# Retiming of the attention phase: look-ahead depth, start of the context division, and the delays between its deferred steps

A Trainium2 kernel in raw Bass, reviewed for correctness before it was run.

## The reference

~~~python
import numpy as np
import jax
import jax.numpy as jnp
def _softmax(x, axis=-1):
    return jax.nn.softmax(x, axis=axis)
def _gelu(x):
    return jax.nn.gelu(x, approximate=True)
def _silu(x):
    return jax.nn.silu(x)
def _sigmoid(x):
    return jax.nn.sigmoid(x)
def _layernorm(x, axis=-1, eps=1e-05):
    m = jnp.mean(x, axis=axis, keepdims=True)
    v = jnp.var(x, axis=axis, keepdims=True)
    return (x - m) / jnp.sqrt(v + eps)
def _scatter_add(tgt, idx, src, axis=0):
    return tgt.at[idx].add(src)
def _segment_sum(src, seg, n):
    return jax.ops.segment_sum(src, seg, n)
kernel_name = 'mk_seq_preln_d1_jaxref_r4_43890f'
def setup_inputs(seed: int=0):
    np.random.seed(seed)
    _w = jnp.asarray
    def _L0_attn_setup():
        import jax, jax.numpy as jnp
        import numpy as np
        HEADS = 32
        key = jax.random.key(seed)
        ks = jax.random.split(key, 5)
        H = 1024
        B, S = (2, 512)
        w_scale = 1.0 / np.sqrt(H)
        return {'x': jax.random.normal(ks[0], (B, S, H), dtype=jnp.float32), 'attn_qkvw': jax.random.normal(ks[1], (H, 3 * H), dtype=jnp.float32) * w_scale, 'attn_qkvb': jax.random.normal(ks[2], (3 * H,), dtype=jnp.float32) * 0.02, 'attn_ow': jax.random.normal(ks[3], (H, H), dtype=jnp.float32) * w_scale, 'attn_ob': jax.random.normal(ks[4], (H,), dtype=jnp.float32) * 0.02}
    _L0_attn_in = _L0_attn_setup()
    def _L0_ffn_setup():
        import jax, jax.numpy as jnp
        import numpy as np
        D = 1024
        F = 2752
        B, S = (4, 512)
        key = jax.random.key(seed)
        k_x, k_g, k_u, k_d = jax.random.split(key, 4)
        scale = 0.02
        return {'x': jax.random.normal(k_x, (B, S, D), dtype=jnp.float32), 'W_gate': jax.random.normal(k_g, (F, D), dtype=jnp.float32) * scale, 'W_up': jax.random.normal(k_u, (F, D), dtype=jnp.float32) * scale, 'W_down': jax.random.normal(k_d, (D, F), dtype=jnp.float32) * scale}
    _L0_ffn_in = _L0_ffn_setup()
    _d = {'L0_attn_x': _L0_attn_in['x'], 'L0_attn_attn_qkvw': _L0_attn_in['attn_qkvw'], 'L0_attn_attn_qkvb': _L0_attn_in['attn_qkvb'], 'L0_attn_attn_ow': _L0_attn_in['attn_ow'], 'L0_attn_attn_ob': _L0_attn_in['attn_ob'], 'L0_ffn_W_gate': _L0_ffn_in['W_gate'], 'L0_ffn_W_up': _L0_ffn_in['W_up'], 'L0_ffn_W_down': _L0_ffn_in['W_down']}
    _x0 = _d['L0_attn_x']
    _d['L0_attn_x'] = jax.random.normal(jax.random.fold_in(jax.random.key(seed), 1), (2, 1024, 1024), dtype=_x0.dtype)
    del _x0
    return _d
def reference(L0_attn_x, L0_attn_attn_qkvw, L0_attn_attn_qkvb, L0_attn_attn_ow, L0_attn_attn_ob, L0_ffn_W_gate, L0_ffn_W_up, L0_ffn_W_down):
    def _L0_attn_ref(x, attn_qkvw, attn_qkvb, attn_ow, attn_ob):
        import jax, jax.numpy as jnp
        import numpy as np
        HEADS = 32
        B, S, H = x.shape
        hd = H // HEADS
        scale = 1.0 / np.sqrt(hd)
        qkv = x @ attn_qkvw + attn_qkvb
        qkv = qkv.reshape(B, S, 3, HEADS, hd)
        q = jnp.transpose(qkv[:, :, 0], (0, 2, 1, 3))
        k = jnp.transpose(qkv[:, :, 1], (0, 2, 1, 3))
        v = jnp.transpose(qkv[:, :, 2], (0, 2, 1, 3))
        scores = jnp.einsum('bhqd,bhkd->bhqk', q, k) * scale
        probs = jax.nn.softmax(scores, axis=-1)
        ctx = jnp.einsum('bhqk,bhkd->bhqd', probs, v)
        ctx = jnp.transpose(ctx, (0, 2, 1, 3)).reshape(B, S, H)
        return ctx @ attn_ow + attn_ob
    def _L0_ffn_ref(x, W_gate, W_up, W_down):
        import jax, jax.numpy as jnp
        import numpy as np
        D = 1024
        F = 2752
        B, S = (4, 512)
        out_shape = x.shape[:-1] + (W_down.shape[0],)
        xt = x.reshape(-1, x.shape[-1])
        up = xt @ W_up.T
        gate = jax.nn.silu(xt @ W_gate.T)
        y = gate * up @ W_down.T
        return y.reshape(out_shape)
    x = L0_attn_x
    x = x + _L0_attn_ref(_layernorm(x, axis=-1), L0_attn_attn_qkvw, L0_attn_attn_qkvb, L0_attn_attn_ow, L0_attn_attn_ob)
    x = x + _L0_ffn_ref(_layernorm(x, axis=-1), L0_ffn_W_gate, L0_ffn_W_up, L0_ffn_W_down)
    return x
_drawn_inputs = setup_inputs
def setup_inputs(seed=0):
    import zlib
    import numpy as np
    out = dict(_drawn_inputs(seed))
    spreads = {}
    factors = {'L0_attn_attn_qkvb': 2.756, 'L0_attn_attn_ob': 2.815}
    for name, (base, spread) in spreads.items():
        noise = np.random.default_rng([zlib.crc32(name.encode()), seed]).standard_normal(out[name].shape)
        drawn = base * np.exp(spread * noise) if base else spread * noise
        out[name] = jnp.asarray(drawn.astype(out[name].dtype))
    for name, factor in factors.items():
        out[name] = (out[name] * factor).astype(out[name].dtype)
    return out
~~~

## The kernel before

This version passed the check below.

~~~python
import concourse.bass as bass
from concourse import mybir
from contextlib import ExitStack
B, S, H, HEADS, HD, F = 2, 1024, 1024, 32, 32, 2752
P = 128
KT = H // P
TT = S // P
NF = (F + P - 1) // P
FL = F - (NF - 1) * P
GH = 8
NG = HEADS // GH
VW = 66
NPU = 5
LAG = 3
DIVIDE = 425
AHEAD = 12
EPS = 1e-5
SCALE = HD ** -0.5
def program(nc, x, wqkv, bqk, bv, wo, bo, wg, wu, wd, ident, out):
    f32, f32r = mybir.dt.float32, mybir.dt.float32r
    ALU, ACT, AX = mybir.AluOpType, mybir.ActivationFunctionType, mybir.AxisListType
    queues = {"pe": [], "act": [], "dve": [], "pool": [], "sp": []}
    ctx = ExitStack()
    class Sem:
        def __init__(self, name):
            self.sem, self.n = ctx.enter_context(nc.semaphore(name)), 0
    sems = {}
    def sem(name):
        if name not in sems:
            sems[name] = Sem(name)
        return sems[name]
    def do(eng, fn, s=None, by=1):
        if s is None:
            queues[eng].append(fn)
            return None
        c = sem(s)
        queues[eng].append(lambda e: fn(e).then_inc(c.sem, by))
        c.n += by
        return (s, c.n)
    waited = {}
    def wait(eng, *values):
        for v in values:
            if v is None or waited.get((eng, v[0]), 0) >= v[1]:
                continue
            waited[eng, v[0]] = v[1]
            c, n = sems[v[0]].sem, v[1]
            queues[eng].append(lambda e, c=c, n=n: e.wait_ge(c, n))
    def dma(dst, src, s, eng="sp"):
        dst, src = (a.bitcast(f32) if a.dtype == f32r else a for a in (dst, src))
        return do(eng, lambda e: e.dma_start(dst, src), s, 16)
    def last(*names):
        return [(k, sems[k].n) for k in names if k in sems and sems[k].n]
    class Phase:
        def __init__(self):
            self.stack = ExitStack()
        def sb(self, name, shape, dt=f32):
            return self.stack.enter_context(nc.sbuf_tensor(name, shape, dt))
    with ctx:
        ps = [ctx.enter_context(nc.psum_tensor(f"ps{i}", [P, 512], f32)) for i in range(8)]
        keep = Phase()
        ctx.enter_context(keep.stack)
        idt = keep.sb("idt", [P, P])
        bqk_c = keep.sb("bqk_c", [P, 2 * KT])
        bv_b = keep.sb("bv_b", [P, H])
        mv = keep.sb("mv", [P, TT, 2])
        st6 = keep.sb("st6", [P, TT, 12])
        rs = keep.sb("rs", [P, 5, TT])
        xh = keep.sb("xh", [P, KT, S], f32r)
        xl = keep.sb("xl", [P, KT, S], f32r)
        mx = keep.sb("mx", [P, 2, TT, 2])
        mm = keep.sb("mm", [P, 2, TT])
        zt = [keep.sb(f"zt{i}", [P, HD]) for i in range(2)]
        zone = -(-nc.sbuf_base // 32) * 32
        def at(name, kb, shape, dt=f32):
            return nc.alloc_sbuf_tensor_at(name, shape, dt, offset=zone + int(1024 * kb))
        wh = at("wh", 0, [P, 2, KT, 256], f32r)
        wl = at("wl", 16, [P, 2, KT, 256], f32r)
        wraw = at("wraw", 32, [P, KT, 256])
        stg = [at(f"stg{i}", 40 + 4 * i, [P, 2, 512], f32r) for i in range(2)]
        qst = [at(f"qst{i}", 48 + 8 * i, [98, S], f32r) for i in range(3)]
        kst = [at(f"kst{i}", 52 + 8 * i, [98, S], f32r) for i in range(3)]
        pu = [at(f"pu{i}", 72 + 4 * i, [P, 512]) for i in range(NPU)]
        pl = [at(f"pl{i}", 72 + 4 * i, [P, 512], f32r) for i in range(NPU)]
        ph = [at(f"ph{i}", 74 + 4 * i, [P, 512], f32r) for i in range(NPU)]
        uu = [at(f"uu{i}", 92 + 4 * i, [65, S]) for i in range(2)]
        vtmp = [at(f"vtmp{i}", 100 + i, [P, 256]) for i in range(2)]
        mh = at("mh", 102, [TT, 2, P], f32r)
        ml = at("ml", 103, [TT, 2, P], f32r)
        vt = [at(f"vt{i}", (104, 120.5)[i], [P, TT, GH, VW], f32r) for i in range(2)]
        ln_x = [at(f"ln_x{i}", 80 + 4 * i, [P, H]) for i in range(4)]
        ln_n = [at(f"ln_n{i}", 40 + 4 * i, [P, H]) for i in range(2)]
        oh = [at(f"oh{i}", (0, 8, 80, 88)[i], [P, KT, 256], f32r) for i in range(4)]
        ol = [at(f"ol{i}", (16, 24, 96, 104)[i], [P, KT, 256], f32r) for i in range(4)]
        oraw = at("oraw", 32, [P, KT, 256])
        ca2, cb2, cr2 = ([at(f"{n}{i}", (40, 112)[i] + k, [P, 512]) for i in range(2)] for n, k in (("ca", 0), ("cb", 2), ("cr", 4)))
        y = at("y", 48, [P, TT, H])
        nn = [at(f"nn{i}", (112, 116, 120, 124, 128, 132, 32, 36)[i], [P, H]) for i in range(TT)]
        bo_b = at("bo_b", 132, [P, H])
        gh = [at(f"gh{i}", 8 * i, [P, KT, P], f32r) for i in range(3)]
        gl = [at(f"gl{i}", 8 * i + 4, [P, KT, P], f32r) for i in range(3)]
        graw = [at(f"graw{i}", 24 + 4 * i, [P, KT, P]) for i in range(2)]
        draw = at("draw", 32, [P, H])
        sg = [at(f"sg{i}", 40 + 2 * i, [P, 512]) for i in range(2)]
        hf = [at(f"hf{i}", 44 + 2 * i, [P, 512]) for i in range(2)]
        hh = [at(f"hh{i}", (96, 104, 80, 88)[i], [P, S], f32r) for i in range(4)]
        hl = [at(f"hl{i}", (100, 108, 84, 92)[i], [P, S], f32r) for i in range(4)]
        dh = [at(f"dh{i}", 112 + 8 * i, [P, H], f32r) for i in range(3)]
        dl = [at(f"dl{i}", 116 + 8 * i, [P, H], f32r) for i in range(3)]
        q_d = nc.dram_tensor("q_d", (B, HEADS, 96, S), f32, kind="Internal").ap()
        k_d = nc.dram_tensor("k_d", (B, HEADS, 96, S), f32, kind="Internal").ap()
        c_d = nc.dram_tensor("c_d", (B, 2, H, S), f32, kind="Internal").ap()
        z_d = nc.dram_tensor("z_d", (B, HEADS, S), f32, kind="Internal").ap()
        r_d = nc.dram_tensor("r_d", (B, HEADS, S), f32, kind="Internal").ap()
        dma(idt[:, :], ident, "d_const")
        dma(bqk_c[:, :], bqk, "d_const")
        const = dma(bv_b[:, :], bv.partition_broadcast(P), "d_const")
        def mm3(dst, ah, al, bh, bl, n, i, tag=None):
            for j, (l, r) in enumerate(((ah, bh), (al, bh), (ah, bl))):
                last = i == n - 1 and j == 2
                t = do("pe", lambda e, l=l, r=r, j=j, last=last: e.matmul(dst, l, r, start=(i == 0 and j == 0), stop=last),
                       tag if last else None)
            return t
        def normalise(tiles, src, dst, ready, free):
            a0, a1 = tiles[0], tiles[-1] + 1
            for t in tiles:
                wait("dve", *ready[t])
                for j in range(2):
                    a = do("dve", lambda e, t=t, j=j: e.bn_stats(st6[:, t, 6 * j:6 * j + 6], src(t)[:, 512 * j:512 * j + 512]), "v_st")
            wait("dve", a)
            for t in tiles:
                a = do("dve", lambda e, t=t: e.bn_aggr(mv[:, t, :], st6[:, t, :]), "v_st")
            wait("dve", a)
            v, s, r, u, q = (rs[:, i, a0:a1] for i in range(5))
            a = do("dve", lambda e: e.tensor_scalar(v, mv[:, a0:a1, 1], EPS, None, ALU.add), "v_var")
            wait("act", a)
            b = do("act", lambda e: e.activation(s, v, ACT.Sqrt), "a_sd")
            wait("dve", b)
            c = do("dve", lambda e: e.reciprocal(r, s), "v_st")
            wait("dve", c)
            c = do("dve", lambda e: e.tensor_tensor(u, r, r, ALU.mult), "v_st")
            wait("dve", c)
            c = do("dve", lambda e: e.tensor_tensor(u, u, v, ALU.mult), "v_st")
            wait("dve", c)
            c = do("dve", lambda e: e.tensor_scalar(u, u, -0.5, 1.5, ALU.mult, ALU.add), "v_st")
            wait("dve", c)
            c = do("dve", lambda e: e.tensor_tensor(q, r, u, ALU.mult), "v_st")
            wait("dve", c)
            done = {}
            for t in tiles:
                wait("dve", *free(t))
                done[t] = do("dve", lambda e, t=t: e.tensor_scalar(dst(t)[:, :], src(t), mv[:, t, 0:1], rs[:, 4, t:t + 1],
                                                                   ALU.subtract, ALU.mult), "v_n")
            return done
        def transposed(t, src, ready, bank_free, x_free):
            for g in range(2):
                n = 2 * (t % 2) + g
                bk = ps[n]
                wait("pe", ready, const, bank_free[n])
                for k in range(4):
                    a = do("pe", lambda e, k=k, g=g, bk=bk: e.transpose(
                        bk[:, P * k:P * k + P], src[:, P * (4 * g + k):P * (4 * g + k) + P], idt[:, :]), "p_tr" if k == 3 else None)
                wait("act", a, *x_free)
                pv = bk[:, :].rearrange("p (k c) -> p k c", k=4)
                oh_, ol_ = (z[:, 4 * g:4 * g + 4, P * t:P * t + P] for z in (xh, xl))
                c = do("act", lambda e, o=oh_, pv=pv: e.activation(o, pv, ACT.Copy), "a_xh")
                wait("dve", c, *x_free)
                bank_free[n] = c = do("dve", lambda e, o=ol_, o2=oh_, pv=pv: e.tensor_tensor(o, pv, o2, ALU.subtract), "v_xl")
            return a, c
        def first_norm(b):
            mem = last("p_y")
            loads, tr, nd = {}, {}, {}
            def load(t):
                wait("sp", *mem, nd.get(t - 4))
                loads[t] = dma(ln_x[t % 4][:, :], x[b, P * t:P * t + P, :], f"d_x{t}")
            for t in range(4):
                load(t)
            yield
            small = last("a_sg", "v_h", "a_hh", "v_hl")
            xfree = last("p_g")
            bank_free = {n: None for n in range(4)}
            for t0 in range(0, TT, 2):
                tiles = [t0, t0 + 1]
                nd.update(normalise(tiles, lambda t: ln_x[t % 4][:, :], lambda t: ln_n[t % 2], {t: [loads[t]] for t in tiles},
                                    lambda t: [tr.get(t - 2)] + small))
                if t0 == 0:
                    yield
                    wait("pe", *small)
                for t in tiles:
                    if t + 4 < TT:
                        load(t + 4)
                    tr[t], c = transposed(t, ln_n[t % 2], nd[t], bank_free, xfree)
                    yield c
        def attention(b, norm):
            deferred = []
            def defer(units, fn):
                deferred.append([units, fn])
            def due():
                for d in deferred:
                    d[0] -= 1
                for d in [d for d in deferred if d[0] <= 0]:
                    deferred.remove(d)
                    d[1]()
            def settled(ready, key):
                while key not in ready:
                    due()
                return ready[key]
            weights_free = last("p_g", "v_gl", "a_gh", "g_dl")
            units = [(g, what) for g in range(NG) for what in (2, 0, 1)]
            w_ready, w_done = {}, {}
            raw_free = [None]
            def load_unit(i):
                g, what = units[i]
                slot = i % 2
                if i:
                    settled(w_ready, i - 1)
                wait("sp", raw_free[0], *weights_free)
                d = dma(wraw[:, :, :], wqkv[what, g], "d_w")
                def part(n):
                    z = slice(2 * n, 2 * n + 2)
                    wait("pool", d, w_done.get(i - 2), *weights_free)
                    a = do("pool", lambda e: e.tensor_scalar(wh[:, slot, z], wraw[:, z, :], 1.0, 0.0, ALU.mult, ALU.add), "g_wh")
                    def low():
                        wait("dve", a, w_done.get(i - 2))
                        b = do("dve", lambda e: e.tensor_tensor(wl[:, slot, z], wraw[:, z, :], wh[:, slot, z], ALU.subtract), "v_wl")
                        if n == 3:
                            raw_free[0] = w_ready[i] = b
                    defer(2, low)
                for n in range(4):
                    defer(5 + n, lambda n=n: part(n))
            nload = [0]
            def loaded(i):
                while nload[0] <= min(i, len(units) - 1):
                    load_unit(nload[0])
                    nload[0] += 1
            bank_free, nbank = {0: None, 1: None}, [0]
            stg_free, nstg = [None, None], [0]
            qk_ready = {}
            v_ready = {}
            v_free = {}
            def bg_bank():
                n = nbank[0] % 2
                nbank[0] += 1
                return n, ps[6 + n]
            def v_group(g):
                i = 3 * g
                loaded(i + 1)
                vv = vt[g % 2]
                wait("pe", settled(w_ready, i))
                for t in range(TT):
                    nb, bgb = bg_bank()
                    wait("pe", settled(bank_free, nb), x_ready.get(t))
                    for k in range(KT):
                        z = slice(P * t, P * t + P)
                        a = mm3(bgb[:, 0:256], xh[:, k, z], xl[:, k, z], wh[:, i % 2, k, :], wl[:, i % 2, k, :], KT, k, "p_v")
                        yield 1.5
                    evacuate_v(g, t, a, nb, bgb)
                w_done[i] = a
                loaded(i + 2)
            vtmp_free, nv = [None, None], [0]
            def evacuate_v(g, t, a, nb, bgb):
                n = nv[0] % 2
                nv[0] += 1
                src = vtmp[n][:, :].rearrange("p (h d) -> p h d", d=HD)
                hi, lo = vt[g % 2][:, t, :, 0:HD], vt[g % 2][:, t, :, HD:2 * HD]
                bank_free.pop(nb, None)
                def biased():
                    wait("dve", a, vtmp_free[n], const, *tail_free)
                    bank_free[nb] = c = do("dve", lambda e: e.tensor_tensor(
                        vtmp[n][:, :], bgb[:, 0:256], bv_b[:, 256 * g:256 * g + 256], ALU.add), "v_v")
                    defer(1, lambda: high(c))
                def high(c):
                    wait("act", c, v_free.get(g - 2), *tail_free)
                    c = do("act", lambda e: e.activation(hi, src, ACT.Copy), "a_vh")
                    defer(1, lambda: low(c))
                def low(c):
                    wait("dve", c, v_free.get(g - 2))
                    vtmp_free[n] = c = do("dve", lambda e: e.tensor_tensor(lo, src, hi, ALU.subtract), "v_vl")
                    if t == TT - 1:
                        v_ready[g] = c
                defer(1, biased)
            def qk_chunk(c, what):
                i = 3 * (c // 2) + 1 + what
                loaded(i)
                wait("pe", settled(w_ready, i))
                cols = slice(P * (c % 2), P * (c % 2) + P)
                for half in range(2):
                    z = slice(512 * half, 512 * half + 512)
                    nb, bgb = bg_bank()
                    wait("pe", settled(bank_free, nb))
                    for k in range(KT):
                        a = mm3(bgb[:, :], wh[:, i % 2, k, cols], wl[:, i % 2, k, cols], xh[:, k, z], xl[:, k, z], KT, k, "p_qk")
                        yield 3
                    evacuate_qk(c, what, half, a, nb, bgb)
                if c % 2:
                    w_done[i] = a
                    loaded(i + 2)
            def evacuate_qk(c, what, half, a, nb, bgb):
                z = slice(512 * half, 512 * half + 512)
                sl = nstg[0] % 2
                nstg[0] += 1
                bias = bqk_c[:, KT * what + c:KT * what + c + 1]
                bank_free.pop(nb, None)
                def high():
                    wait("act", a, stg_free[sl], const, *last("p_tr"))
                    d = do("act", lambda e: e.activation(stg[sl][:, 0, :], bgb[:, :], ACT.Identity, bias=bias), "a_qh")
                    defer(1, lambda: low(d))
                def low(d):
                    wait("dve", d, stg_free[sl])
                    bank_free[nb] = d = do("dve", lambda e: e.scalar_tensor_tensor(
                        stg[sl][:, 1, :], bgb[:, :], bias, stg[sl][:, 0, :], ALU.add, ALU.subtract), "v_ql")
                    wait("sp", d)
                    dst, three = (q_d, (0, 0, 1)) if what == 0 else (k_d, (0, 1, 0))
                    for r, part in enumerate(three):
                        for h in range(4 * c, 4 * c + 4):
                            o = HD * (h - 4 * c)
                            d = dma(dst[b, h, HD * r:HD * r + HD, z], stg[sl][o:o + HD, part, :], f"d_stg{sl}")
                    stg_free[sl] = d
                    qk_ready.setdefault(c, []).append(d)
                defer(1, high)
            def background():
                for c in range(1, KT):
                    if c % 2 == 0:
                        yield from v_group(c // 2)
                    yield from qk_chunk(c, 0)
                    yield from qk_chunk(c, 1)
            st_done, stack_ready, m_ready = {}, {}, {}
            st_free, a_free, pv_free = [None] * 2, [None] * 2, [None] * 2
            p_free = [None] * NPU
            u_free = [None] * 2
            seen = {"a": 0, "st": 0}
            ones = []
            def load_stack(j):
                if j >= HEADS:
                    return
                while len(qk_ready.get(j // 4, ())) < 4:
                    due()
                wait("sp", *qk_ready[j // 4], st_done.get(j - 3))
                dma(qst[j % 3][0:96, :], q_d[b, j], f"d_st{j % 3}")
                stack_ready[j] = dma(kst[j % 3][0:96, :], k_d[b, j], f"d_st{j % 3}")
            def scores(j, t, half):
                wait("pe", stack_ready[j])
                if True:
                    n = seen["a"] % 2
                    seen["a"] += 1
                    bk = ps[2 + n]
                    wait("pe", a_free[n])
                    a = do("pe", lambda e, half=half, bk=bk: e.matmul(
                        bk[:, :], qst[j % 3][0:96, P * t:P * t + P], kst[j % 3][0:96, 512 * half:512 * half + 512],
                        start=True, stop=True), "p_a")
                    wait("dve", a)
                    a_free[n] = do("dve", lambda e, half=half, bk=bk: e.reduce_max(mx[:, j % 2, t, half:half + 1], bk[:, :], AX.X), "v_mx")
                if t == TT - 1 and half == 1:
                    wait("dve", a_free[0], a_free[1])
                    a = do("dve", lambda e: e.reduce_max(mm[:, j % 2, :], mx[:, j % 2, :, :], AX.X), "v_mm")
                    defer(2, lambda: maximum_to_rows(j, a))
            def maximum_to_rows(j, a):
                n = seen["a"] % 2
                seen["a"] += 1
                bk = ps[2 + n]
                wait("pe", a, a_free[n])
                a = do("pe", lambda e: e.transpose(bk[0:TT, 0:P], mm[:, j % 2, :], idt[:, :]), "p_m")
                def split():
                    wait("dve", a, m_ready.get(j - 2))
                    c = do("dve", lambda e: e.tensor_copy(mh[:, j % 2, :], bk[0:TT, 0:P]), "v_mh")
                    wait("dve", c)
                    a_free[n] = c = do("dve", lambda e: e.tensor_tensor(ml[:, j % 2, :], bk[0:TT, 0:P], mh[:, j % 2, :], ALU.subtract), "v_ml")
                    wait("sp", c)
                    dma(qst[j % 3][96:97, :], mh[:, j % 2, :], f"d_m{j % 2}")
                    m_ready[j] = dma(qst[j % 3][97:98, :], ml[:, j % 2, :], f"d_m{j % 2}")
                defer(1, split)
            pend = []
            def probs(j, t, half):
                if t == 0:
                    wait("pe", settled(m_ready, j), *ones)
                if True:
                    n = seen["st"]
                    seen["st"] += 1
                    bk, sl = ps[n % 2], n % NPU
                    wait("pe", st_free[n % 2])
                    a = do("pe", lambda e, half=half, bk=bk: e.matmul(
                        bk[:, :], kst[j % 3][:, P * t:P * t + P], qst[j % 3][:, 512 * half:512 * half + 512],
                        start=True, stop=True), "p_st")
                    st_done[j] = a
                    wait("act", a, p_free[sl])
                    e1 = do("act", lambda e, sl=sl, bk=bk: e.activation(pu[sl][:, :], bk[:, :], ACT.Exp, scale=SCALE), "a_p")
                    st_free[n % 2] = e2 = do("act", lambda e, sl=sl, bk=bk: e.activation(ph[sl][:, :], bk[:, :], ACT.Exp, scale=SCALE), "a_ph")
                    rest.append((j, t, half, sl, n, e2))
            rest = []
            def remainder(j, t, half, sl, n, e2):
                if True:
                    eng = "pool" if n % 16 in POOL_PL else "dve"
                    wait(eng, e2, p_free[sl])
                    d = do(eng, lambda e, sl=sl: e.tensor_tensor(pl[sl][:, :], pu[sl][:, :], ph[sl][:, :], ALU.subtract),
                           "g_pl" if eng == "pool" else "v_pl")
                    pend.append((j, t, half, sl, e2, d))
            def context(j, t, half, sl, ready_h, ready_l):
                g = j // GH
                bk = ps[4 + half]
                vv = vt[g % 2][:, t, j % GH, 0:65]
                if t == 0:
                    wait("pe", pv_free[half], settled(v_ready, g))
                wait("pe", ready_h)
                do("pe", lambda e: e.matmul(bk[0:65, :], vv, ph[sl][:, :], start=(t == 0), stop=False))
                wait("pe", ready_l)
                a = do("pe", lambda e: e.matmul(bk[0:65, :], vv, pl[sl][:, :], start=False, stop=(t == TT - 1)), "p_pv")
                p_free[sl] = a
                if t == TT - 1:
                    if j % GH == GH - 1:
                        v_free[g] = a
                    n = j % 2
                    def evacuate():
                        wait("act", a, u_free[n])
                        pv_free[half] = c = do("act", lambda e: e.activation(
                            uu[n][:, 512 * half:512 * half + 512], bk[0:65, :], ACT.Copy), "a_u")
                        if half == 1:
                            wait("sp", c)
                            dma(c_d[b, 0, HD * j:HD * j + HD, :], uu[n][0:HD, :], f"d_u{n}")
                            dma(c_d[b, 1, HD * j:HD * j + HD, :], uu[n][HD:2 * HD, :], f"d_u{n}")
                            u_free[n] = dma(z_d[b, j:j + 1, :], uu[n][64:65, :], f"d_u{n}")
                            if j % 4 == 3:
                                sums.append((j // 4, u_free[0], u_free[1]))
                    defer(1, evacuate)
            sums, inverse_ready, c_ready = [], {}, {}
            zt_free, c_free = [None, None], [None, None]
            wo_free, wo_ready = [None], {}
            def inverse(c, *stored):
                n = c % 2
                flat = lambda d: d[b, 4 * c:4 * c + 4, :].rearrange("h (a n) -> (h a) n", n=HD)
                wait("sp", *stored, zt_free[n])
                d = dma(zt[n][:, :], flat(z_d), f"d_z{n}")
                def divide():
                    wait("dve", d)
                    a = do("dve", lambda e: e.reciprocal(zt[n][:, :], zt[n][:, :]), "v_r")
                    wait("sp", a)
                    zt_free[n] = inverse_ready[c] = dma(flat(r_d), zt[n][:, :], f"d_r{n}")
                defer(3, divide)
            def divided(c, half, eng, n=0):
                settled(inverse_ready, c)
                ca, cb, cr = ca2[n], cb2[n], cr2[n]
                z, q = slice(P * c, P * c + P), slice(512 * half, 512 * half + 512)
                wait("sp", c_free[n], inverse_ready[c], *last("d_stg0", "d_stg1", "d_u0", "d_u1"), *(last("p_pv", "v_vl") if n else []))
                dma(ca[:, :], c_d[b, 0, z, q], f"d_c{n}")
                dma(cb[:, :], c_d[b, 1, z, q], f"d_c{n}")
                for i in range(4):
                    d = dma(cr[HD * i:HD * i + HD, :], r_d[b, 4 * c + i, q].partition_broadcast(HD), f"d_c{n}")
                taken = last("p_qk", "p_v")
                def work():
                    wait(eng, d)
                    a = do(eng, lambda e: e.tensor_tensor(ca[:, :], ca[:, :], cb[:, :], ALU.add), "g_c")
                    wait(eng, a)
                    a = do(eng, lambda e: e.tensor_tensor(ca[:, :], ca[:, :], cr[:, :], ALU.mult), "g_c")
                    defer(2, lambda: high(a))
                def high(a):
                    wait("act", a, *taken)
                    a = do("act", lambda e: e.activation(xh[:, c, q], ca[:, :], ACT.Copy), "a_ch")
                    defer(1, lambda: low(a))
                def low(a):
                    wait("dve", a, *taken)
                    c_free[n] = c_ready[c, half] = do("dve", lambda e: e.tensor_tensor(
                        xl[:, c, q], ca[:, :], xh[:, c, q], ALU.subtract), "v_cl")
                defer(3, work)
            def load_wo(i, eng, *free):
                wait("sp", wo_free[0], *free)
                d = dma(oraw[:, :, :], wo[i], "d_o")
                def part(n):
                    z = slice(2 * n, 2 * n + 2)
                    wait(eng, d, *free)
                    if eng == "pool":
                        a = do("pool", lambda e: e.tensor_scalar(oh[i][:, z], oraw[:, z, :], 1.0, 0.0, ALU.mult, ALU.add), "g_oh")
                    else:
                        a = do("act", lambda e: e.activation(oh[i][:, z], oraw[:, z, :], ACT.Copy), "a_oh")
                    def low():
                        wait("dve", a, *free)
                        o = do("dve", lambda e: e.tensor_tensor(ol[i][:, z], oraw[:, z, :], oh[i][:, z], ALU.subtract), "v_ol")
                        if n == 3:
                            wo_free[0] = wo_ready[i] = o
                    defer(2, low)
                for n in range(4):
                    defer(5 + n, lambda n=n: part(n))
            def run(gen):
                for _ in gen:
                    due()
            x_ready = {}
            loaded(0)
            tail_free = last("p_y", "v_y")
            wait("pe", *tail_free)
            first_v = v_group(0)
            for t in range(TT):
                x_ready[t] = next(norm)
                for _ in range(KT if t else 0):
                    next(first_v, None)
                    due()
            run(first_v)
            wait("pe", *last("v_xl"))
            run(qk_chunk(0, 0))
            run(qk_chunk(0, 1))
            while len(qk_ready.get(0, ())) < 4:
                due()
            mem = last("d_out", "v_y", "p_y", "v_n")
            wait("dve", *mem)
            for i in range(3):
                ones.append(do("dve", lambda e, i=i: e.memset(kst[i][96:98, :].bitcast(f32), -1.0), "v_one"))
            for i in range(2):
                ones.append(do("dve", lambda e, i=i: e.memset(vt[i][:, :, :, 64:65].bitcast(f32), 1.0), "v_one"))
            wait("sp", *mem)
            wait("act", *mem)
            wait("pool", *mem)
            wait("pe", *last("v_xl"))
            load_stack(0)
            load_stack(1)
            marks = [(0, 96), (48, 288), (80, 384), (112, 576), (144, 672), (176, 864), (208, 960)]
            def target(s):
                for (s0, w0), (s1, w1) in zip(marks, marks[1:]):
                    if s <= s1:
                        return w0 + (w1 - w0) * (s - s0) / (s1 - s0)
                return 1e9
            bg, spent = background(), 0
            def fill(s):
                nonlocal spent
                while spent < target(s) + 4:
                    w = next(bg, None)
                    if w is None:
                        break
                    spent += w
            for i in range(2 * AHEAD):
                scores(i // 16, i // 2 % TT, i % 2)
                due()
                while spent < 4 * (i + 1):
                    spent += next(bg)
            for u in range(2 * HEADS * TT):
                j, t, half = u // 16, u // 2 % TT, u % 2
                if u % 16 == 0:
                    load_stack(j + 2)
                if sums and u % 4 == 2:
                    inverse(*sums.pop(0))
                if u >= DIVIDE and (u - DIVIDE) % 6 == 0 and (u - DIVIDE) // 6 < 14:
                    n = (u - DIVIDE) // 6
                    divided(n // 2, n % 2, "pool")
                if u in (DIVIDE, DIVIDE + 30):
                    load_wo(int(u > DIVIDE), "pool", *last("p_qk", "p_v", "v_wl"))
                probs(j, t, half)
                if len(rest) > 1:
                    remainder(*rest.pop(0))
                n = u + 2 * AHEAD
                if n < 2 * HEADS * TT:
                    scores(n // 16, n // 2 % TT, n % 2)
                due()
                if len(pend) > LAG:
                    context(*pend.pop(0))
                fill((u + 1) / 2)
            while rest:
                remainder(*rest.pop(0))
            while pend:
                context(*pend.pop(0))
                due()
            while deferred:
                due()
            inverse(*sums.pop(0))
            for half in range(2):
                divided(KT - 1, half, "dve", half)
            for half in range(2):
                settled(c_ready, (KT - 1, half))
            return c_ready, wo_ready, load_wo, settled
        def project(b, gone, c_ready, wo_ready, load_wo, settled):
            wait("sp", *gone)
            settled(wo_ready, 1)
            load_wo(2, "act", *gone)
            xd = [dma(y[:, t, :], x[b, P * t:P * t + P, :], f"d_x{t}") for t in range(TT)]
            bod = dma(bo_b[:, :], bo.partition_broadcast(P), "d_bo")
            settled(wo_ready, 2)
            load_wo(3, "act", *gone)
            settled(wo_ready, 3)
            ybo = []
            for t in range(TT):
                wait("pool", xd[t], bod)
                ybo.append(do("pool", lambda e, t=t: e.tensor_tensor(y[:, t, :], y[:, t, :], bo_b[:, :], ALU.add), "g_y"))
            bank_free = [None] * 8
            wait("pe", *last("a_ph", "a_p", "v_mx", "v_ml", "a_u", "v_v", "v_ql"))
            yd, nd, half_done = {}, {}, {}
            for half in range(2):
                for ts in ((0, 1, 2, 3), (4, 5, 6, 7)):
                    for cs in (range(KT - 1), (KT - 1,)):
                        for t in ts:
                            bk = ps[t]
                            q = slice(P * t, P * t + P)
                            wait("pe", bank_free[t], wo_ready[2 * half], wo_ready[2 * half + 1])
                            for c in cs:
                                wait("pe", c_ready[c, t // 4])
                                for n in range(2):
                                    z = slice(256 * n, 256 * n + 256)
                                    for j, (l, r) in enumerate(((xh, oh), (xl, oh), (xh, ol))):
                                        end = c == KT - 1 and j == 2
                                        a = do("pe", lambda e, l=l, r=r, c=c, n=n, j=j, end=end, q=q, z=z, bk=bk, half=half: e.matmul(
                                            bk[:, z], l[:, c, q], r[2 * half + n][:, c, :], start=(c == 0 and j == 0 and n == 0),
                                            stop=end, skip_group_check=True), "p_o" if end and n == 1 else None)
                            if c == KT - 1:
                                wait("dve", a, ybo[t])
                                z = slice(512 * half, 512 * half + 512)
                                bank_free[t] = yd[t, half] = do("dve", lambda e, t=t, z=z, bk=bk: e.tensor_tensor(
                                    y[:, t, z], bk[:, :], y[:, t, z], ALU.add), "v_y")
                                if half == 1 and t % 2 == 1:
                                    tiles = [t - 1, t]
                                    nd.update(normalise(tiles, lambda t: y[:, t, :], lambda t: nn[t],
                                                        {t: [yd[t, 0], yd[t, 1]] for t in tiles}, lambda t: last("g_y", "v_ol")))
                half_done[half] = a
            return nd, half_done, bank_free
        def ffn(b, nd, half_done, o_free, before_last):
            width = [P] * (NF - 1) + [FL]
            graw_free, gready, gfree = [None] * 2, {}, {}
            draw_free, dready, dfree = [None], {}, {}
            def load_gu(i):
                if i >= 2 * NF:
                    return
                f, w = divmod(i, 2)[0], width[i // 2]
                src = (wg, wu)[i % 2]
                r, sl = graw[i % 2], i % 3
                wait("sp", graw_free[i % 2], half_done[0])
                a = dma(r[:, :, :], src[f], f"d_g{i % 2}")
                wait("act", a, gfree.get(i - 3), half_done[0])
                a = do("act", lambda e: e.activation(gh[sl][:, :, :], r[:, :, :], ACT.Copy), "a_gh")
                wait("dve", a, gfree.get(i - 3))
                graw_free[i % 2] = gready[i] = do("dve", lambda e: e.tensor_tensor(gl[sl][:, :, :], r[:, :, :], gh[sl][:, :, :], ALU.subtract), "v_gl")
            def load_d(f):
                if f >= NF:
                    return
                sl, w = f % 3, width[f]
                wait("sp", draw_free[0], *n_gone)
                a = dma(draw[0:w, :], wd[P * f:P * f + w, :], "d_d")
                wait("pool", a, dfree.get(f - 3))
                a = do("pool", lambda e: e.tensor_scalar(dh[sl][0:w, :], draw[0:w, :], 1.0, 0.0, ALU.mult, ALU.add), "g_dh")
                wait("pool", a)
                draw_free[0] = dready[f] = do("pool", lambda e: e.tensor_tensor(dl[sl][0:w, :], draw[0:w, :], dh[sl][0:w, :], ALU.subtract), "g_dl")
            hready, hfree = {}, {}
            sg_free, hf_free = [None] * 2, [None] * 2
            ny = [0]
            ysum = {}
            def gate_up(f):
                w = width[f]
                for what in range(2):
                    i = 2 * f + what
                    wait("pe", gready[i])
                    for half in range(2):
                        z = slice(512 * half, 512 * half + 512)
                        bk = ps[2 * what + half]
                        wait("pe", gfree_b[2 * what + half])
                        if f == 0:
                            wait("pe", *x_ready[4 * half:4 * half + 4])
                        for k in range(KT):
                            a = mm3(bk[0:w, :], gh[i % 3][:, k, 0:w], gl[i % 3][:, k, 0:w], xh[:, k, z], xl[:, k, z], KT, k, "p_g")
                        if what == 0:
                            wait("act", a, sg_free[half])
                            gfree_b[half] = sgd[half] = do("act", lambda e, half=half, bk=bk: e.activation(
                                sg[half][0:w, :], bk[0:w, :], ACT.Silu), "a_sg")
                        else:
                            wait("dve", a, sgd[half], hf_free[half])
                            gfree_b[2 + half] = sg_free[half] = c = do("dve", lambda e, half=half, bk=bk: e.tensor_tensor(
                                hf[half][0:w, :], bk[0:w, :], sg[half][0:w, :], ALU.mult), "v_h")
                            wait("act", c, hfree.get(f - 4))
                            c = do("act", lambda e, half=half, z=z: e.activation(hh[f % 4][0:w, z], hf[half][0:w, :], ACT.Copy), "a_hh")
                            wait("dve", c, hfree.get(f - 4))
                            hf_free[half] = c = do("dve", lambda e, half=half, z=z: e.tensor_tensor(
                                hl[f % 4][0:w, z], hf[half][0:w, :], hh[f % 4][0:w, z], ALU.subtract), "v_hl")
                            hready.setdefault(f, []).append(c)
                    gfree[i] = a
            def down(fs):
                for t in range(TT):
                    for half in range(2):
                        n = ny[0] % 4
                        ny[0] += 1
                        bk = ps[4 + n]
                        z = slice(512 * half, 512 * half + 512)
                        q = slice(P * t, P * t + P)
                        wait("pe", yfree[n])
                        for i, f in enumerate(fs):
                            w = width[f]
                            wait("pe", *hready[f], dready[f])
                            a = mm3(bk[:, :], hh[f % 4][0:w, q], hl[f % 4][0:w, q], dh[f % 3][0:w, z], dl[f % 3][0:w, z], len(fs), i, "p_y")
                        wait("dve", a, ysum.get((t, half)))
                        ysum[t, half] = yfree[n] = do("dve", lambda e, t=t, z=z, bk=bk: e.tensor_tensor(y[:, t, z], bk[:, :], y[:, t, z], ALU.add), "v_y")
                    if fs[-1] == NF - 1:
                        wait("sp", yfree[n], ysum[t, 0])
                        dma(out[b, P * t:P * t + P, :], y[:, t, :], "d_out")
                for f in fs:
                    hfree[f] = dfree[f] = a
            sgd = [None] * 2
            groups = [[f, f + 1] for f in range(0, NF, 2)]
            for i in range(3):
                load_gu(i)
            bank_free = dict(enumerate(o_free[:4]))
            x_ready = []
            for t in range(TT):
                x_ready.append(transposed(t, nn[t], nd[t], bank_free, [half_done[1]])[1])
            gfree_b = [bank_free[n] for n in range(4)]
            yfree = o_free[4:]
            n_gone = last("p_tr")
            load_d(0)
            load_d(1)
            todo = []
            for f in range(NF):
                gate_up(f)
                if f == NF - 1:
                    before_last()
                load_gu(2 * f + 3)
                load_gu(2 * f + 4)
                if todo and f % 2 == 0:
                    fs = todo.pop(0)
                    down(fs)
                    if f == NF - 2:
                        before_last()
                    load_d(fs[-1] + 1)
                    load_d(fs[-1] + 2)
                if f % 2 == 1:
                    todo.append(groups[f // 2])
            for fs in todo:
                down(fs)
        norm = first_norm(0)
        next(norm)
        next(norm)
        for b in range(B):
            got = attention(b, norm)
            gone = last("p_pv", "p_st", "p_a", "p_m", "a_u", "a_p", "a_ph", "v_pl", "g_pl", "v_mx", "v_mm", "v_ml", "d_m0", "d_m1", "d_u0", "d_u1",
                        "v_vl", "d_st0", "d_st1", "d_st2")
            nd, half_done, o_free = project(b, gone, *got)
            norm = first_norm(b + 1) if b + 1 < B else iter(())
            ffn(b, nd, half_done, o_free, lambda: next(norm, None))
        wait("sp", *last(*sems))
        block = ctx.enter_context(nc.Block())
        def play(name):
            def body(e):
                for fn in queues[name]:
                    fn(e)
            return body
        block.tensor(play("pe"))
        block.scalar(play("act"))
        block.vector(play("dve"))
        block.gpsimd(play("pool"))
        block.sync(play("sp"))
POOL_PL = (1, 4, 7, 10, 13)
def kernel(L0_attn_x, L0_attn_attn_qkvw, L0_attn_attn_qkvb, L0_attn_attn_ow, L0_attn_attn_ob,
           L0_ffn_W_gate, L0_ffn_W_up, L0_ffn_W_down):
    import numpy as np
    import concourse.bacc as bacc
    from concourse.bass_utils import run_bass_kernel_spmd
    c = np.ascontiguousarray
    qkvb = np.asarray(L0_attn_attn_qkvb)
    def rows_first(w):
        pad = np.zeros((NF * P, H), w.dtype)
        pad[:F] = w
        return c(pad.reshape(NF, P, KT, P).transpose(0, 3, 2, 1))
    arrays = {
        "x": c(np.asarray(L0_attn_x)),
        "wqkv": c(np.asarray(L0_attn_attn_qkvw).reshape(KT, P, 3, NG, 256).transpose(2, 3, 1, 0, 4)),
        "bqk": c(qkvb[:2 * H].reshape(2 * KT, P).T),
        "bv": c(qkvb[2 * H:]),
        "wo": c(np.asarray(L0_attn_attn_ow).reshape(KT, P, 4, 256).transpose(2, 1, 0, 3)),
        "bo": c(np.asarray(L0_attn_attn_ob)),
        "wg": rows_first(np.asarray(L0_ffn_W_gate)),
        "wu": rows_first(np.asarray(L0_ffn_W_up)),
        "wd": c(np.asarray(L0_ffn_W_down).T),
        "ident": np.eye(P, dtype=np.float32),
    }
    nc = bacc.Bacc("TRN2", target_bir_lowering=False, num_devices=1)
    args = [nc.dram_tensor(f"in_{n}", a.shape, mybir.dt.from_np(a.dtype), kind="ExternalInput").ap() for n, a in arrays.items()]
    args.append(nc.dram_tensor("out_0", (B, S, H), mybir.dt.float32, kind="ExternalOutput").ap())
    program(nc, *args)
    r = run_bass_kernel_spmd(nc, [{f"in_{n}": a for n, a in arrays.items()}], core_ids=[0])
    return r.results[0]["out_0"]
~~~

## The change

The change retunes the software pipeline of the attention phase so that no in-order engine queue stalls on a producer that is still running. Scores run 11 tiles ahead instead of 12. The row-maximum split and the context evacuation are queued at once instead of one unit later. The reciprocal and the steps of the context division get longer delays so that their DMAs have landed when the engines reach them, and the division starts five units earlier to make up for it. Leftover `if True:` blocks are flattened.

~~~diff
--- before.py
+++ after.py
@@ -11,10 +11,10 @@
 NG = HEADS // GH
 VW = 66
 NPU = 5
 LAG = 3
-DIVIDE = 425
-AHEAD = 12
+DIVIDE = 420
+AHEAD = 11
 EPS = 1e-5
 SCALE = HD ** -0.5
 def program(nc, x, wqkv, bqk, bv, wo, bo, wg, wu, wd, ident, out):
     f32, f32r = mybir.dt.float32, mybir.dt.float32r
@@ -338,18 +338,17 @@
                 dma(qst[j % 3][0:96, :], q_d[b, j], f"d_st{j % 3}")
                 stack_ready[j] = dma(kst[j % 3][0:96, :], k_d[b, j], f"d_st{j % 3}")
             def scores(j, t, half):
                 wait("pe", stack_ready[j])
-                if True:
-                    n = seen["a"] % 2
-                    seen["a"] += 1
-                    bk = ps[2 + n]
-                    wait("pe", a_free[n])
-                    a = do("pe", lambda e, half=half, bk=bk: e.matmul(
-                        bk[:, :], qst[j % 3][0:96, P * t:P * t + P], kst[j % 3][0:96, 512 * half:512 * half + 512],
-                        start=True, stop=True), "p_a")
-                    wait("dve", a)
-                    a_free[n] = do("dve", lambda e, half=half, bk=bk: e.reduce_max(mx[:, j % 2, t, half:half + 1], bk[:, :], AX.X), "v_mx")
+                n = seen["a"] % 2
+                seen["a"] += 1
+                bk = ps[2 + n]
+                wait("pe", a_free[n])
+                a = do("pe", lambda e, half=half, bk=bk: e.matmul(
+                    bk[:, :], qst[j % 3][0:96, P * t:P * t + P], kst[j % 3][0:96, 512 * half:512 * half + 512],
+                    start=True, stop=True), "p_a")
+                wait("dve", a)
+                a_free[n] = do("dve", lambda e, half=half, bk=bk: e.reduce_max(mx[:, j % 2, t, half:half + 1], bk[:, :], AX.X), "v_mx")
                 if t == TT - 1 and half == 1:
                     wait("dve", a_free[0], a_free[1])
                     a = do("dve", lambda e: e.reduce_max(mm[:, j % 2, :], mx[:, j % 2, :, :], AX.X), "v_mm")
                     defer(2, lambda: maximum_to_rows(j, a))
@@ -366,34 +365,32 @@
                     a_free[n] = c = do("dve", lambda e: e.tensor_tensor(ml[:, j % 2, :], bk[0:TT, 0:P], mh[:, j % 2, :], ALU.subtract), "v_ml")
                     wait("sp", c)
                     dma(qst[j % 3][96:97, :], mh[:, j % 2, :], f"d_m{j % 2}")
                     m_ready[j] = dma(qst[j % 3][97:98, :], ml[:, j % 2, :], f"d_m{j % 2}")
-                defer(1, split)
+                split()
             pend = []
             def probs(j, t, half):
                 if t == 0:
                     wait("pe", settled(m_ready, j), *ones)
-                if True:
-                    n = seen["st"]
-                    seen["st"] += 1
-                    bk, sl = ps[n % 2], n % NPU
-                    wait("pe", st_free[n % 2])
-                    a = do("pe", lambda e, half=half, bk=bk: e.matmul(
-                        bk[:, :], kst[j % 3][:, P * t:P * t + P], qst[j % 3][:, 512 * half:512 * half + 512],
-                        start=True, stop=True), "p_st")
-                    st_done[j] = a
-                    wait("act", a, p_free[sl])
-                    e1 = do("act", lambda e, sl=sl, bk=bk: e.activation(pu[sl][:, :], bk[:, :], ACT.Exp, scale=SCALE), "a_p")
-                    st_free[n % 2] = e2 = do("act", lambda e, sl=sl, bk=bk: e.activation(ph[sl][:, :], bk[:, :], ACT.Exp, scale=SCALE), "a_ph")
-                    rest.append((j, t, half, sl, n, e2))
+                n = seen["st"]
+                seen["st"] += 1
+                bk, sl = ps[n % 2], n % NPU
+                wait("pe", st_free[n % 2])
+                a = do("pe", lambda e, half=half, bk=bk: e.matmul(
+                    bk[:, :], kst[j % 3][:, P * t:P * t + P], qst[j % 3][:, 512 * half:512 * half + 512],
+                    start=True, stop=True), "p_st")
+                st_done[j] = a
+                wait("act", a, p_free[sl])
+                e1 = do("act", lambda e, sl=sl, bk=bk: e.activation(pu[sl][:, :], bk[:, :], ACT.Exp, scale=SCALE), "a_p")
+                st_free[n % 2] = e2 = do("act", lambda e, sl=sl, bk=bk: e.activation(ph[sl][:, :], bk[:, :], ACT.Exp, scale=SCALE), "a_ph")
+                rest.append((j, t, half, sl, n, e2))
             rest = []
             def remainder(j, t, half, sl, n, e2):
-                if True:
-                    eng = "pool" if n % 16 in POOL_PL else "dve"
-                    wait(eng, e2, p_free[sl])
-                    d = do(eng, lambda e, sl=sl: e.tensor_tensor(pl[sl][:, :], pu[sl][:, :], ph[sl][:, :], ALU.subtract),
-                           "g_pl" if eng == "pool" else "v_pl")
-                    pend.append((j, t, half, sl, e2, d))
+                eng = "pool" if n % 16 in POOL_PL else "dve"
+                wait(eng, e2, p_free[sl])
+                d = do(eng, lambda e, sl=sl: e.tensor_tensor(pl[sl][:, :], pu[sl][:, :], ph[sl][:, :], ALU.subtract),
+                       "g_pl" if eng == "pool" else "v_pl")
+                pend.append((j, t, half, sl, e2, d))
             def context(j, t, half, sl, ready_h, ready_l):
                 g = j // GH
                 bk = ps[4 + half]
                 vv = vt[g % 2][:, t, j % GH, 0:65]
@@ -418,9 +415,9 @@
                             dma(c_d[b, 1, HD * j:HD * j + HD, :], uu[n][HD:2 * HD, :], f"d_u{n}")
                             u_free[n] = dma(z_d[b, j:j + 1, :], uu[n][64:65, :], f"d_u{n}")
                             if j % 4 == 3:
                                 sums.append((j // 4, u_free[0], u_free[1]))
-                    defer(1, evacuate)
+                    evacuate()
             sums, inverse_ready, c_ready = [], {}, {}
             zt_free, c_free = [None, None], [None, None]
             wo_free, wo_ready = [None], {}
             def inverse(c, *stored):
@@ -432,9 +429,9 @@
                     wait("dve", d)
                     a = do("dve", lambda e: e.reciprocal(zt[n][:, :], zt[n][:, :]), "v_r")
                     wait("sp", a)
                     zt_free[n] = inverse_ready[c] = dma(flat(r_d), zt[n][:, :], f"d_r{n}")
-                defer(3, divide)
+                defer(6, divide)
             def divided(c, half, eng, n=0):
                 settled(inverse_ready, c)
                 ca, cb, cr = ca2[n], cb2[n], cr2[n]
                 z, q = slice(P * c, P * c + P), slice(512 * half, 512 * half + 512)
@@ -448,18 +445,18 @@
                     wait(eng, d)
                     a = do(eng, lambda e: e.tensor_tensor(ca[:, :], ca[:, :], cb[:, :], ALU.add), "g_c")
                     wait(eng, a)
                     a = do(eng, lambda e: e.tensor_tensor(ca[:, :], ca[:, :], cr[:, :], ALU.mult), "g_c")
-                    defer(2, lambda: high(a))
+                    defer(3, lambda: high(a))
                 def high(a):
                     wait("act", a, *taken)
                     a = do("act", lambda e: e.activation(xh[:, c, q], ca[:, :], ACT.Copy), "a_ch")
                     defer(1, lambda: low(a))
                 def low(a):
                     wait("dve", a, *taken)
                     c_free[n] = c_ready[c, half] = do("dve", lambda e: e.tensor_tensor(
                         xl[:, c, q], ca[:, :], xh[:, c, q], ALU.subtract), "v_cl")
-                defer(3, work)
+                defer(5, work)
             def load_wo(i, eng, *free):
                 wait("sp", wo_free[0], *free)
                 d = dma(oraw[:, :, :], wo[i], "d_o")
                 def part(n):
~~~

## The check

The check is the build for the chip, then a run in the instruction-level simulator with its race detector on. The run must end, and the outputs must be finite and agree with the reference within bounds. The ways it can end:

A. it passes
B. a data race: two accesses to the same memory (SBUF, PSUM or DRAM) that nothing orders, a PSUM bank conflict among them
C. a semaphore race: a wait that different increments can meet, or an increment or clear that is not ordered with a wait and can change what the wait sees
D. deadlock or hang: instructions wait on each other for ever, whether the build finds the cycle, the simulator stops, or the run times out
E. NaN or inf turns up in an output or on the way
F. wrong values: finite, but they differ from the reference by more than the check allows
G. a read of memory that was never written or still holds another tile's data, or an access out of bounds
H. the build refuses the kernel: no space, an operand or instruction that the hardware rules do not allow, or a check of the builder such as low-precision accumulation
I. the chip stops the program with an error

## The review, before the run

Every wait names a semaphore value already counted when the wait is queued, so trace order is a valid execution order. A run-time deadlock would need a wait on a later increment, and none exists. The two real risks are builder loops that never end and "free" marks that are still stale when a buffer is reused.

**Builder loops.** `load_stack(8)` runs at u=96. By u=95 `fill` has pushed the background past 292, and chunk 2 ends at 288, so the loop finishes. `load_stack(12)` has 388 against 384. With `AHEAD = 11` the prologue leaves `spent` at 90 instead of 96, and `fill` at u=0 makes up the difference. Safe.

**AHEAD.** Scores of head j finish at u=16j-7 and `maximum_to_rows` runs at 16j-6. `m_ready[j]` exists before `probs` needs it at 16j. Stack j is loaded at 16j-32 and first scored at 16j-22. Safe.

**Immediate `split()`.** `a_free[n]` is set before any other use of that bank. `mh` and `ml` still wait for `m_ready.get(j - 2)`. The DMA into qst rows 96 and 97 follows the SP wait on `st_done[j-3]`. Safe.

**Immediate `evacuate()`.** ACT waits for the last `p_pv` and for `u_free[n]`, and `pv_free[half]` is set before the next head's first context. `sums` holds exactly one entry when the tail pops it. Safe.

**`defer(6, divide)`.** Chunk 6 is stored at u=451, `inverse` runs at 454 and the reciprocal at 459. Its `divided` call comes at 492. Safe.

**DIVIDE = 420.** The background ends at u=413 and the last staging DMAs are queued at 415. `last("d_stg0", "d_stg1", ...)` therefore covers the bytes that ca, cb and cr overlay, and `taken` is final. Safe.

**Steps of `divided`.** This is the place that deserves the least trust. All 14 pool calls use the default `n=0`, so they share `ca2[0]`, `cb2[0]`, `cr2[0]` and the semaphore `d_c0`. Calls come every 6 units (`(u - DIVIDE) % 6 == 0`). The only guard on reuse is `wait("sp", c_free[n], ...)`, and `c_free[n]` is assigned only when `low` is traced.

- Before: the call precedes `due()` in its unit, so `defer(3, work)` runs at u+2, `high` at u+4 and `low` at u+5. The next call at u+6 sees the new mark.
- After: `work` runs at u+4, `high` at u+7 and `low` at u+8. The next call at u+6 comes before `low`.

No extra `due()` shortens this, because `inverse_ready`, `m_ready`, `v_ready` and `qk_ready` are all present in this range and the background is exhausted.

For b=0, the call at u=420 queues six DMAs on `d_c0`, reaching 96. The call at u=426 finds `c_free[0]` still `None`. Its `inverse_ready[0]`, `d_stg*` and `d_u*` waits were already taken at 420, since the last evacuation was at 419. The only SP waits in between belong to `load_wo` (`p_qk`, `p_v`, `v_wl`), and they say nothing about `d_c0` or `g_c`.

SP can therefore issue the second six DMAs into the same tiles while the first six are in flight. Nothing orders them against the first chunk's pool add and multiply, ACT's copy into `xh`, or DVE's subtract into `xl`. The Trainium skill's "DMA: Bandwidth & Descriptors" page says that sharing a queue does not order DMAs; only the completion semaphore does. Later calls wait only for `low` of two calls earlier, so the overlap repeats.

The same overlap lets the second batch's increments help meet the pool's wait for `d_c0 >= 96`, which is a semaphore race. The values would also suffer, since chunk 0 could be computed from the other half's columns. The conflicting writes begin before that wait matters, so the memory conflict should be reported first.

Shapes, dtypes and instruction forms are unchanged, and the flattened blocks keep their bodies.

Chances: A 4%, B 77%, C 13%, D 1%, E 1%, F 3%, G 1%, H 0%, I 0%.

Forecast: B.

## The result

The version failed with a data race.

~~~text
RaceCondition: Single-core race (core 0)
WRITE(ca0_98) without proper synchronization with prior op WRITE(ca0_98) that updates d_c0 to 16, but this WRITE only waited on d_c0 >= 0. Both are SDMA packets (numbered per (queue, engine) ring, over the whole run, in the order their producers registered them): prior is packets on HWDGE queue of SP (qSPDynamicHW) engines 0,1,2,3,4,5,6,7,8,9,10,11,12,13,14,15 (#609 on engine 0); current is packets on HWDGE queue of SP (qSPDynamicHW) engines 0,1,2,3,4,5,6,7,8,9,10,11,12,13,14,15 (#616 on engine 0): same ring (engine 0), but no packet from #609 up to (not including) #616 carries DMB or WB, and  [cut]
Prior Instruction I-35645 :  SP DMACopy wait:S[d_u1]>=624 out=[dt.float32@ca0_98_set:[[512, 128], [1, 512]]] in=[dt.float32@c_d_set:[[1024, 128], [1, 512]]] queue=qSPDynamicHW mode=Copy oob_is_err=True cce_op=AluOpType.bypass single_packet=False ant_dge_precooked=True  update:S[d_c0]+=16
Current Instruction I-35655 :  SP DMACopy out=[dt.float32@ca0_98_set:[[512, 128], [1, 512]]] in=[dt.float32@c_d_set+512:[[1024, 128], [1, 512]]] queue=qSPDynamicHW mode=Copy oob_is_err=True cce_op=AluOpType.bypass single_packet=False ant_dge_precooked=True  update:S[d_c0]+=16
~~~

## The repair

A later version passed the same check. Against the failing version:

~~~diff
--- before.py
+++ after.py
@@ -435,7 +435,7 @@
                 settled(inverse_ready, c)
                 ca, cb, cr = ca2[n], cb2[n], cr2[n]
                 z, q = slice(P * c, P * c + P), slice(512 * half, 512 * half + 512)
-                wait("sp", c_free[n], inverse_ready[c], *last("d_stg0", "d_stg1", "d_u0", "d_u1"), *(last("p_pv", "v_vl") if n else []))
+                wait("sp", c_free[n], inverse_ready[c], *last("d_stg0", "d_stg1", "d_u0", "d_u1"), v_free[NG - 2] if n else None)
                 dma(ca[:, :], c_d[b, 0, z, q], f"d_c{n}")
                 dma(cb[:, :], c_d[b, 1, z, q], f"d_c{n}")
                 for i in range(4):
@@ -532,7 +532,7 @@
                     inverse(*sums.pop(0))
                 if u >= DIVIDE and (u - DIVIDE) % 6 == 0 and (u - DIVIDE) // 6 < 14:
                     n = (u - DIVIDE) // 6
-                    divided(n // 2, n % 2, "pool")
+                    divided(n // 2, n % 2, "pool", n % 2)
                 if u in (DIVIDE, DIVIDE + 30):
                     load_wo(int(u > DIVIDE), "pool", *last("p_qk", "p_v", "v_wl"))
                 probs(j, t, half)
~~~

## Which parts matter

Each of these was run through the same check:

- only the part of the repair at lines 438 to 438 (from `wait("sp", c_free[n], inverse_ready[c], *last("d_stg0", "d_stg1", "d_u`) of the failing version: failed with a data race, as before
- only the part of the repair at lines 535 to 535 (from `divided(n // 2, n % 2, "pool")`) of the failing version: passed the check

## Why

**The fault.** The two longer delays in `divided` outlast the spacing of its calls. All 14 calls from the unit loop read `divided(n // 2, n % 2, "pool")`. The fourth argument is left at its default `n=0`, so every call shares `ca2[0]`, `cb2[0]`, `cr2[0]` and the semaphore `d_c0`.

The reuse guard is `c_free[n]` in `wait("sp", c_free[n], ...)`. That entry is written only when `low` is traced. If `low` has not been traced yet, the guard holds an older mark or `None`, and `wait` skips `None`.

**The count.** A call in unit u comes before that unit's `due()`.

- Before the change, `defer(3, work)`, `defer(2, ...)` and `defer(1, ...)` put `work` at u+2, `high` at u+4 and `low` at u+5. The next call at u+6 found the new mark.
- After the change, `defer(5, work)` and `defer(3, lambda: high(a))` put `work` at u+4, `high` at u+7 and `low` at u+8. The next call at u+6 comes first.
- By the same count, either delay alone would be enough: `low` at u+7 with only the first, or at u+6 but after the call with only the second (not run).

**How the message arises.** The first call is at u=420 with chunk 0, half 0. Head 25's last context is queued at u=419. By then 13 odd heads have stored three DMAs each on `d_u1`, and 13 × 3 × 16 = 624, which is the prior instruction's `wait:S[d_u1]>=624`.

The second call is at u=426 with chunk 0, half 1, which reads `c_d_set+512`. `c_free[0]` is still `None`, and the other values were already waited for at u=420, so `wait` drops them. The current instruction therefore prints no wait at all. The waits that `load_wo` puts on SP in between do not concern `d_c0`. The checker sees two writes of `ca0_98` that nothing orders, hence `only waited on d_c0 >= 0`.

**The repair.** Line 535 passes `n % 2` as the fourth argument, so the calls alternate between the two buffer sets and between `d_c0` and `d_c1`. The same set now comes back after 12 units, and `low` is traced at u+8, so `c_free[n]` is current at every reuse. That is a real cure: the SP wait now names the DVE subtract that last reads `ca`, and the increments of `d_c0` no longer mix two batches in flight. The runs agree, since line 535 alone passed.

Line 438 has nothing to do with the fault and alone failed as before, because every call from the unit loop stays at `n=0`, where its new term is `None` and the old one was empty. Set 1 starts at 112 KB and lies inside `vt0` (104 to 120.5 KB), which last serves group 2. The old term `last("p_pv", "v_vl")` already covers that. The new term `v_free[NG - 2]` waits only for group 2's last context matmul. It narrows the wait once set 1 is used in the loop. No run shown measures a gain in time.

**Not settled.** The checker stopped at the first conflict. Whether it would next have reported the unordered pool, ACT and DVE reads of the same tiles, or the shared count on `d_c0`, is not run. So is restoring the old delays.

## On a chip

Yes, it would very likely do harm: SP can load half 1's columns over `ca`, `cb` and `cr` before pool has read half 0's, giving finite but wrong context values that depend on timing. This rests on the code, where no SP wait queued between the two batches depends on the first batch's landing or on its readers, and on the Trainium skill's page "DMA: Bandwidth & Descriptors", which says that sharing a queue does not make an earlier DMA's write finish before a later one's; no chip run is shown.

## The review in hindsight

The review was right in both cause and letter. The deciding step was turning the `defer` counts into units: "`work` runs at u+4, `high` at u+7 and `low` at u+8. The next call at u+6 comes before `low`." It set that against the six-unit call spacing and the single buffer set selected by the default `n=0`.

It then checked that nothing else could stand in for the guard. It noted that the `d_stg*` and `d_u*` waits had been taken at u=420 and that the waits of `load_wo` say nothing about `d_c0`. The tool's current instruction prints no wait, and its source offset of 512 is half 1 of chunk 0, so the two calls it named are the two reported. It also expected the memory conflict to be reported ahead of the shared semaphore count; the memory conflict is the one fault the check reported.

## What to carry to other kernels

When a generator queues work through delayed callbacks, a "free" mark exists only once the callback that sets it has been traced; reading it earlier yields an old value or none, which silently weakens or drops the wait. After any change to delays, add up the whole chain from the call to the callback that sets the mark, and compare it with the distance to the next use of the same buffer set. If the mark is not set before the next use reads it, the wait is missing or stale, and that includes a callback that runs in the same unit but after the use. Rotating more sets widens the distance, but each set's memory and semaphore then need the same check. Sharing one DMA queue does not order two loads into one tile.
